# A change to a kernel

A Trainium2 kernel in raw Bass. Each change is traced through the code before it is run; then its result is given, and at the end why.

## The inputs

From the reference program:

~~~python
kernel_name = 'mk_recurrent_d1_jaxref_r8_56b3d5'
~~~

The reference program's inputs, by name, type and shape:

~~~text
L0_attn_inputs: float32 [16, 512, 128]
L0_attn_W_rkv: float32 [128, 384]
L0_attn_b_rkv: float32 [384]
L0_attn_W_o: float32 [128, 128]
L0_attn_b_o: float32 [128]
L0_attn_nu_log: float32 [128]
L0_attn_gamma_log: float32 [128]
L0_ffn_weight: float32 [128, 128]
L0_ffn_bias: float32 [128]
~~~

## The kernel

This version passes the check below.

~~~python
import concourse.bass as bass
from concourse import mybir
from contextlib import ExitStack
def build(nc, x_in, w_rkv, b_rkv, w_o, b_o, nu_log, gamma_log, w_ffn, b_ffn, out):
    f32, fp8 = mybir.dt.float32, mybir.dt.float8e4
    ALU, ACT, AX = mybir.AluOpType, mybir.ActivationFunctionType, mybir.AxisListType
    SEQS, L, D = x_in.shape
    P = 128
    TPP = L // P
    W = TPP * D
    GS = 4
    NG = SEQS // GS
    TILES = GS * TPP
    QB = 32
    BPS = W // QB
    BPW = D // QB
    FP6_MAX = 7.5
    EPS_LN, EPS_SCALE, EPS_DEN = 1e-5, 1e-30, 1e-6
    FP8_SHIFT = 64.0
    DEN_SCALE = 2.0 ** -32
    LN_EXP_SET, SILU_TANH_SET = 6, 18
    x_v = x_in.rearrange("s (p j) f -> p s (j f)", j=TPP)
    out_v = out.rearrange("s (p j) f -> p s (j f)", j=TPP)
    ctx = ExitStack()
    with ctx:
        def sb(name, shape, dt=f32):
            return ctx.enter_context(nc.sbuf_tensor(name, shape, dt))
        def ps(name):
            return ctx.enter_context(nc.psum_tensor(name, [P, W], f32))
        def sem(name):
            return ctx.enter_context(nc.semaphore(name))
        x_all = sb("x_all", [P, SEQS * W])
        xnT_all = sb("xnT_all", [P, SEQS * W])
        xdT_all = sb("xdT_all", [P, SEQS * W])
        stats = sb("stats", [P, TILES, 6])
        mean2 = sb("mean2", [P, TILES])
        negmean = sb("negmean", [P, TILES])
        mdiff = sb("mdiff", [P, TILES])
        m2 = sb("m2", [P, TILES])
        var = sb("var", [P, TILES])
        rstd = sb("rstd", [P, TILES])
        xn = sb("xn", [P, GS, W])
        absmax = sb("absmax", [P, GS * BPS])
        scale = sb("scale", [P, GS * BPS])
        iscale = sb("iscale", [P, GS * BPS])
        q = sb("q", [P, GS, W], fp8)
        xd = sb("xd", [P, GS, W])
        k = sb("k", [P, GS, W])
        kv = sb("kv", [P, GS, W])
        num = sb("num", [P, GS, W])
        den = sb("den", [P, GS, W])
        recept = sb("recept", [P, GS, W])
        gate = sb("gate", [P, GS, W])
        gated = sb("gated", [P, GS, W])
        wrkv_sb = sb("wrkv_sb", [P, 3 * D])
        wo_sb = sb("wo_sb", [P, D])
        wos_sb = sb("wos_sb", [P, D])
        wf_sb = sb("wf_sb", [P, D])
        wq = sb("wq", [P, D], fp8)
        wd = sb("wd", [P, D])
        wdT = sb("wdT", [P, D])
        wmax = sb("wmax", [P, BPW])
        wscale = sb("wscale", [P, BPW])
        wiscale = sb("wiscale", [P, BPW])
        ident = sb("ident", [P, P])
        cols = sb("cols", [P, 7])
        b_r, b_k, b_v, b_oc, b_f, nu, gl = (cols[:, c:c + 1] for c in range(7))
        half_br = sb("half_br", [P, 1])
        nu_gl = sb("nu_gl", [P, 1])
        exp_nu = sb("exp_nu", [P, 1])
        lam = sb("lam", [P, 1])
        gam1 = sb("gam1", [P, 1])
        gam = sb("gam", [P, 1])
        eps_ln_den = sb("eps_ln_den", [P, 1])
        minus_half = sb("minus_half", [P, TILES])
        xnT_ps, xdT_ps, k_ps, v_ps = ps("xnT_ps"), ps("xdT_ps"), ps("k_ps"), ps("v_ps")
        r_ps, z_ps, s_ps, o_ps = ps("r_ps"), ps("z_ps"), ps("s_ps"), ps("o_ps")
        w_loaded = sem("w_loaded")
        cols_loaded = sem("cols_loaded")
        ident_zero = sem("ident_zero")
        ident_ready = sem("ident_ready")
        consts_ready = sem("consts_ready")
        nu_gl_ready = sem("nu_gl_ready")
        exps_ready = sem("exps_ready")
        wd_ready = sem("wd_ready")
        wdT_done = sem("wdT_done")
        wdT_ready = sem("wdT_ready")
        wos_ready = sem("wos_ready")
        wchain = sem("wchain")
        act_chain = sem("act_chain")
        x_first = [sem(f"x_first{s}") for s in range(GS)]
        x_loaded = sem("x_loaded")
        stored = sem("stored")
        stats_done = sem("stats_done")
        moments = sem("moments")
        var_ready = sem("var_ready")
        rstd_ready = sem("rstd_ready")
        xn_ready = sem("xn_ready")
        absmax_ready = sem("absmax_ready")
        scale_ready = sem("scale_ready")
        iscale_ready = sem("iscale_ready")
        q_ready = sem("q_ready")
        xd_ready = sem("xd_ready")
        xnT_done = sem("xnT_done")
        xdT_done = sem("xdT_done")
        xnT_ready = sem("xnT_ready")
        xdT_ready = sem("xdT_ready")
        k_done = sem("k_done")
        v_done = sem("v_done")
        r_done = sem("r_done")
        z_done = sem("z_done")
        s_done = sem("s_done")
        o_done = sem("o_done")
        k_ready = sem("k_ready")
        kv_ready = sem("kv_ready")
        y2_ready = sem("y2_ready")
        y1_ready = sem("y1_ready")
        den_ready = sem("den_ready")
        num_ready = sem("num_ready")
        ln_ready = sem("ln_ready")
        inv_ready = sem("inv_ready")
        ratio_ready = sem("ratio_ready")
        recept_ready = sem("recept_ready")
        gate_ready = sem("gate_ready")
        mixed_ready = sem("mixed_ready")
        gated_ready = sem("gated_ready")
        result_ready = sem("result_ready")
        block = ctx.enter_context(nc.Block())
        def seq(g, s):
            return bass.ds(g * (GS * W) + s * W, W)
        def blocks(ap):
            return ap.rearrange("p (b i) -> p b i", i=QB)
        def spread(ap):
            n = ap.shape[1]
            return ap.rearrange("p (b i) -> p b i", i=1).to_broadcast([P, n, QB])
        @block.sync
        def _(sp):
            for s in range(GS):
                sp.dma_start(x_all[:, s * W:(s + 1) * W], x_v[:, s, :]).then_inc(x_first[s], 16)
            for g in range(1, NG):
                sp.dma_start(x_all[:, g * GS * W:(g + 1) * GS * W].rearrange("p (s n) -> p s n", s=GS),
                             x_v[:, g * GS:(g + 1) * GS, :]).then_inc(x_loaded, 16)
                sp.wait_ge(x_loaded, g * 16)
            with sp.Fori(0, NG) as g:
                for s in range(GS):
                    sp.wait_ge(result_ready, g * GS + (s + 1))
                    sp.dma_start(out_v[:, bass.ds(g * GS + s, 1), :].rearrange("p s n -> p (s n)"),
                                 x_all[:, seq(g, s)]).then_inc(stored, 16)
            sp.wait_ge(stored, SEQS * 16)
        @block.gpsimd
        def _(pool):
            nc.gpsimd.memset(ident[:, :], 0.0).then_inc(ident_zero, 1)
            nc.gpsimd.memset(minus_half[:, :], -0.5).then_inc(ident_zero, 1)
            pool.wait_ge(ident_zero, 2)
            nc.gpsimd.affine_select(out=ident[:, :], in_=ident[:, :], compare_op=ALU.not_equal, fill=1.0, base=0,
                                    pattern=[[-1, P]], channel_multiplier=1).then_inc(ident_ready, 1)
            def inv_std(g):
                pool.wait_ge(var_ready, g + 1)
                nc.gpsimd.tensor_tensor(rstd[:, :], var[:, :], minus_half[:, :], ALU.pow).then_inc(rstd_ready, 1)
            def dequantise(g):
                pool.wait_ge(ident_ready, 1)
                pool.wait_ge(q_ready, g + 1)
                nc.gpsimd.tensor_tensor(blocks(xd[:, :, :].rearrange("p s n -> p (s n)")),
                                        blocks(q[:, :, :].rearrange("p s n -> p (s n)")),
                                        spread(scale[:, :]), ALU.mult).then_inc(xd_ready, 1)
            def ratios(g):
                for s in range(GS):
                    pool.wait_ge(num_ready, g * GS + (s + 1))
                    pool.wait_ge(inv_ready, g * GS + (s + 1))
                    nc.gpsimd.tensor_tensor(num[:, s, :], num[:, s, :], den[:, s, :], ALU.mult)\
                        .then_inc(ratio_ready, 1)
            inv_std(0)
            dequantise(0)
            with pool.Fori(0, NG - 1) as g:
                inv_std(g + 1)
                ratios(g)
                dequantise(g + 1)
            ratios(NG - 1)
        @block.vector
        def _(dve):
            def statistics(g):
                for j in range(TILES):
                    if type(g) is int:
                        if j % TPP == 0:
                            dve.wait_ge(x_first[j // TPP], 16)
                    elif j == 0:
                        dve.wait_ge(x_loaded, g * 16)
                    ins = nc.vector.bn_stats(stats[:, j, :], x_all[:, bass.ds(g * (GS * W) + j * D, D)])
                ins.then_inc(stats_done, 1)
                dve.wait_ge(stats_done, g + 1)
                nc.vector.tensor_tensor(mdiff[:, :], stats[:, :, 1], stats[:, :, 4], ALU.subtract)\
                    .then_inc(moments, 1)
                nc.vector.tensor_tensor(m2[:, :], stats[:, :, 2], stats[:, :, 5], ALU.add).then_inc(moments, 1)
                nc.vector.tensor_tensor(mean2[:, :], stats[:, :, 1], stats[:, :, 4], ALU.add).then_inc(moments, 1)
                dve.wait_ge(moments, g * 5 + 1)
                nc.vector.scalar_tensor_tensor(mdiff[:, :], mdiff[:, :], D / 4.0, mdiff[:, :], ALU.mult, ALU.mult)\
                    .then_inc(moments, 1)
                dve.wait_ge(moments, g * 5 + 3)
                nc.vector.tensor_scalar(negmean[:, :], mean2[:, :], -0.5, None, ALU.mult)
                dve.wait_ge(moments, g * 5 + 4)
                nc.vector.tensor_tensor(m2[:, :], m2[:, :], mdiff[:, :], ALU.add).then_inc(moments, 1)
                dve.wait_ge(moments, g * 5 + 5)
                nc.vector.tensor_scalar(var[:, :], m2[:, :], 1.0 / D, EPS_LN, ALU.mult, ALU.add)\
                    .then_inc(var_ready, 1)
            def normalise(g):
                dve.wait_ge(rstd_ready, g + 1)
                for j in range(TILES):
                    c = j % TPP
                    nc.vector.tensor_scalar(xn[:, j // TPP, c * D:(c + 1) * D],
                                            x_all[:, bass.ds(g * (GS * W) + j * D, D)],
                                            negmean[:, j:j + 1], rstd[:, j:j + 1], ALU.add, ALU.mult)\
                        .then_inc(xn_ready, 1)
            def quantise(g):
                dve.wait_ge(xn_ready, (g + 1) * TILES)
                nc.vector.tensor_reduce(absmax[:, :], xn[:, :, :].rearrange("p s (b i) -> p (s b) i", i=QB), AX.X,
                                        ALU.max, apply_absolute_value=True).then_inc(absmax_ready, 1)
                dve.wait_ge(absmax_ready, g + 1)
                nc.vector.tensor_scalar(scale[:, :], absmax[:, :], FP8_SHIFT / FP6_MAX, FP8_SHIFT * EPS_SCALE,
                                        ALU.mult, ALU.max).then_inc(scale_ready, 1)
                dve.wait_ge(scale_ready, g + 1)
                nc.vector.reciprocal(iscale[:, :], scale[:, :]).then_inc(iscale_ready, 1)
                dve.wait_ge(x_first[0], 16)
                dve.wait_ge(iscale_ready, g + 1)
                for s in range(GS):
                    ins = nc.vector.tensor_tensor(blocks(q[:, s, :]), blocks(xn[:, s, :]),
                                            spread(iscale[:, s * BPS:(s + 1) * BPS]), ALU.mult, saturate=False)
                ins.then_inc(q_ready, 1)
            def mix(g, s):
                n = g * GS + (s + 1)
                dve.wait_ge(k_ready, n)
                dve.wait_ge(v_done, n)
                nc.vector.scalar_tensor_tensor(kv[:, s, :], v_ps[:, :], b_v, k[:, s, :], ALU.add, ALU.mult)\
                    .then_inc(kv_ready, 1)
                nc.vector.tensor_tensor_scan(den[:, s, :], lam[:, 0:1].to_broadcast([P, W]), k[:, s, :], 0.0,
                                             ALU.mult, ALU.add).then_inc(y2_ready, 1)
                dve.wait_ge(kv_ready, n)
                nc.vector.tensor_tensor_scan(num[:, s, :], lam[:, 0:1].to_broadcast([P, W]), kv[:, s, :], 0.0,
                                             ALU.mult, ALU.add).then_inc(y1_ready, 1)
                dve.wait_ge(y2_ready, n)
                nc.vector.scalar_tensor_tensor(den[:, s, :], k[:, s, :], gam[:, 0:1], den[:, s, :],
                                               ALU.mult, ALU.add).then_inc(den_ready, 1)
                dve.wait_ge(y1_ready, n)
                nc.vector.scalar_tensor_tensor(num[:, s, :], kv[:, s, :], gam[:, 0:1], num[:, s, :],
                                               ALU.mult, ALU.add).then_inc(num_ready, 1)
            def receive(g, s):
                n = g * GS + (s + 1)
                dve.wait_ge(recept_ready, n)
                dve.wait_ge(ratio_ready, n)
                nc.vector.scalar_tensor_tensor(num[:, s, :], recept[:, s, :], 1.0, num[:, s, :], ALU.add, ALU.mult)\
                    .then_inc(mixed_ready, 1)
            def gating(g, s):
                n = g * GS + (s + 1)
                dve.wait_ge(gate_ready, n)
                dve.wait_ge(s_done, n)
                nc.vector.scalar_tensor_tensor(gated[:, s, :], s_ps[:, :], b_oc, gate[:, s, :], ALU.add, ALU.mult)\
                    .then_inc(gated_ready, 1)
            def residual(g, s):
                dve.wait_ge(o_done, g * GS + (s + 1))
                nc.vector.tensor_tensor(x_all[:, seq(g, s)], o_ps[:, :], x_all[:, seq(g, s)], ALU.add)\
                    .then_inc(result_ready, 1)
            def gates(g):
                for i in range(GS + 2):
                    if i < GS:
                        receive(g, i)
                    if 0 <= i - 1 < GS:
                        gating(g, i - 1)
                    if 0 <= i - 2 < GS:
                        residual(g, i - 2)
            statistics(0)
            nc.vector.memset(eps_ln_den[:, :], EPS_DEN * DEN_SCALE).then_inc(consts_ready, 1)
            dve.wait_ge(cols_loaded, 7 * 16)
            nc.vector.tensor_tensor(nu_gl[:, :], nu, gl, ALU.add).then_inc(nu_gl_ready, 1)
            nc.vector.tensor_scalar(half_br[:, :], b_r, 0.5, None, ALU.mult).then_inc(consts_ready, 1)
            normalise(0)
            quantise(0)
            dve.wait_ge(exps_ready, 1)
            nc.vector.tensor_scalar(gam[:, :], gam1[:, :], -1.0, None, ALU.add).then_inc(consts_ready, 1)
            dve.wait_ge(w_loaded, 3 * 16)
            nc.vector.tensor_scalar(wos_sb[:, :], wo_sb[:, :], 0.5 * DEN_SCALE, None, ALU.mult)\
                .then_inc(wos_ready, 1)
            nc.vector.tensor_reduce(wmax[:, :], blocks(wf_sb[:, :]), AX.X, ALU.max, apply_absolute_value=True)\
                .then_inc(wchain, 1)
            dve.wait_ge(wchain, 1)
            nc.vector.tensor_scalar(wscale[:, :], wmax[:, :], FP8_SHIFT / FP6_MAX, FP8_SHIFT * EPS_SCALE,
                                    ALU.mult, ALU.max).then_inc(wchain, 1)
            dve.wait_ge(wchain, 2)
            nc.vector.reciprocal(wiscale[:, :], wscale[:, :]).then_inc(wchain, 1)
            dve.wait_ge(wchain, 3)
            nc.vector.tensor_tensor(blocks(wq[:, :]), blocks(wf_sb[:, :]), spread(wiscale[:, :]), ALU.mult, saturate=False)\
                .then_inc(wchain, 1)
            dve.wait_ge(wchain, 4)
            nc.vector.tensor_tensor(blocks(wd[:, :]), blocks(wq[:, :]), spread(wscale[:, :]), ALU.mult)\
                .then_inc(wd_ready, 1)
            dve.wait_ge(exps_ready, 2)
            dve.wait_ge(consts_ready, 3)
            with dve.Fori(0, NG - 1) as g:
                for s in range(GS):
                    mix(g, s)
                    if s == 1:
                        statistics(g + 1)
                normalise(g + 1)
                quantise(g + 1)
                gates(g)
            for s in range(GS):
                mix(NG - 1, s)
            gates(NG - 1)
        @block.scalar
        def _(act):
            def load_set(n):
                act.add_instruction(mybir.InstLoadActFuncSet(
                    name=nc.get_next_instruction_name(), engine=mybir.EngineType.Activation, act_func_set_id=n,
                    ins=[], outs=[]))
            for i, (dst, src) in enumerate((
                    (b_r, b_rkv[0:D]), (b_k, b_rkv[D:2 * D]), (b_v, b_rkv[2 * D:3 * D]), (b_oc, b_o), (b_f, b_ffn),
                    (nu, nu_log), (gl, gamma_log))):
                act.dma_start(dst, src.rearrange("(p a) -> p a", a=1)).then_inc(cols_loaded, 16)
            act.dma_start(wrkv_sb[:, :], w_rkv).then_inc(w_loaded, 16)
            act.dma_start(wo_sb[:, :], w_o).then_inc(w_loaded, 16)
            act.dma_start(wf_sb[:, :], w_ffn).then_inc(w_loaded, 16)
            load_set(LN_EXP_SET)
            act.wait_ge(nu_gl_ready, 1)
            nc.scalar.activation(gam1[:, :], nu_gl[:, :], ACT.Exp).then_inc(exps_ready, 1)
            nc.scalar.activation(exp_nu[:, :], nu, ACT.Exp).then_inc(act_chain, 1)
            act.wait_ge(act_chain, 1)
            nc.scalar.activation(lam[:, :], exp_nu[:, :], ACT.Exp, scale=-1.0).then_inc(exps_ready, 1)
            act.wait_ge(consts_ready, 2)
            def evacuate(g):
                for s in range(GS):
                    n = g * GS + (s + 1)
                    act.wait_ge(xnT_done, n)
                    nc.scalar.activation(xnT_all[:, seq(g, s)], xnT_ps[:, :], ACT.Copy).then_inc(xnT_ready, 1)
                    act.wait_ge(xdT_done, n)
                    nc.scalar.activation(xdT_all[:, seq(g, s)], xdT_ps[:, :], ACT.Copy).then_inc(xdT_ready, 1)
            def keys(g, s):
                act.wait_ge(k_done, g * GS + (s + 1))
                nc.scalar.activation(k[:, s, :], k_ps[:, :], ACT.Exp, bias=b_k).then_inc(k_ready, 1)
            def reciprocals(g, s):
                n = g * GS + (s + 1)
                act.wait_ge(den_ready, n)
                nc.scalar.activation(den[:, s, :], den[:, s, :], ACT.Ln, bias=eps_ln_den[:, 0:1], scale=DEN_SCALE)\
                    .then_inc(ln_ready, 1)
                act.wait_ge(ln_ready, n)
                nc.scalar.activation(den[:, s, :], den[:, s, :], ACT.Exp, scale=-1.0).then_inc(inv_ready, 1)
            def mix(g):
                for s in range(GS + 1):
                    if s < GS:
                        keys(g, s)
                    if s:
                        reciprocals(g, s - 1)
            def gates(g):
                load_set(SILU_TANH_SET)
                for s in range(GS):
                    n = g * GS + (s + 1)
                    act.wait_ge(r_done, n)
                    nc.scalar.activation(recept[:, s, :], r_ps[:, :], ACT.Tanh, bias=half_br[:, 0:1], scale=0.5)\
                        .then_inc(recept_ready, 1)
                    act.wait_ge(z_done, n)
                    nc.scalar.activation(gate[:, s, :], z_ps[:, :], ACT.Silu, bias=b_f).then_inc(gate_ready, 1)
            act.wait_ge(wdT_done, 1)
            nc.scalar.activation(wdT[:, :], o_ps[:, 0:D], ACT.Copy).then_inc(wdT_ready, 1)
            evacuate(0)
            with act.Fori(0, NG - 1) as g:
                mix(g)
                gates(g)
                evacuate(g + 1)
                load_set(LN_EXP_SET)
            mix(NG - 1)
            gates(NG - 1)
        @block.tensor
        def _(pe):
            def transposed(bank):
                return bank[:, :].rearrange("f (p j) -> f p j", j=TPP)
            def transposes(g):
                for s in range(GS):
                    n = g * GS + (s + 1)
                    pe.wait_ge(xn_ready, g * TILES + (s + 1) * TPP)
                    if s:
                        pe.wait_ge(xnT_ready, n - 1)
                    for j in range(TPP):
                        ins = nc.tensor.transpose(transposed(xnT_ps)[:, :, j], xn[:, s, j * D:(j + 1) * D], ident[:, :])
                    ins.then_inc(xnT_done, 1)
                    pe.wait_ge(xd_ready, g + 1)
                    if s:
                        pe.wait_ge(xdT_ready, n - 1)
                    for j in range(TPP):
                        ins = nc.tensor.transpose(transposed(xdT_ps)[:, :, j], xd[:, s, j * D:(j + 1) * D], ident[:, :])
                    ins.then_inc(xdT_done, 1)
            def keys_values(g, s):
                n = g * GS + (s + 1)
                pe.wait_ge(xnT_ready, n)
                if s:
                    pe.wait_ge(k_ready, n - 1)
                nc.tensor.matmul(k_ps[:, :], wrkv_sb[:, D:2 * D], xnT_all[:, seq(g, s)], start=True, stop=True)\
                    .then_inc(k_done, 1)
                if s:
                    pe.wait_ge(kv_ready, n - 1)
                nc.tensor.matmul(v_ps[:, :], wrkv_sb[:, 2 * D:3 * D], xnT_all[:, seq(g, s)], start=True, stop=True)\
                    .then_inc(v_done, 1)
            def gates_in(g, s):
                n = g * GS + (s + 1)
                if s:
                    pe.wait_ge(recept_ready, n - 1)
                nc.tensor.matmul(r_ps[:, :], wrkv_sb[:, 0:D], xnT_all[:, seq(g, s)], start=True, stop=True)\
                    .then_inc(r_done, 1)
                pe.wait_ge(xdT_ready, n)
                if s:
                    pe.wait_ge(gate_ready, n - 1)
                nc.tensor.matmul(z_ps[:, :], wdT[:, :], xdT_all[:, seq(g, s)], start=True, stop=True)\
                    .then_inc(z_done, 1)
            def project(g, s):
                n = g * GS + (s + 1)
                pe.wait_ge(mixed_ready, n)
                if s:
                    pe.wait_ge(gated_ready, n - 1)
                nc.tensor.matmul(s_ps[:, :], wos_sb[:, :], num[:, s, :], start=True, stop=True).then_inc(s_done, 1)
            def untranspose(g, s):
                n = g * GS + (s + 1)
                pe.wait_ge(gated_ready, n)
                if s:
                    pe.wait_ge(result_ready, n - 1)
                for j in range(TPP):
                    ins = nc.tensor.transpose(o_ps[:, j * D:(j + 1) * D],
                                              gated[:, s, :].rearrange("f (p j) -> f p j", j=TPP)[:, :, j], ident[:, :])
                ins.then_inc(o_done, 1)
            def gates_out(g):
                for s in range(GS + 1):
                    if s < GS:
                        project(g, s)
                    if s:
                        untranspose(g, s - 1)
            pe.wait_ge(ident_ready, 1)
            pe.wait_ge(wd_ready, 1)
            nc.tensor.transpose(o_ps[:, 0:D], wd[:, :], ident[:, :]).then_inc(wdT_done, 1)
            transposes(0)
            pe.wait_ge(w_loaded, 3 * 16)
            pe.wait_ge(wos_ready, 1)
            pe.wait_ge(wdT_ready, 1)
            with pe.Fori(0, NG - 1) as g:
                for s in range(GS):
                    keys_values(g, s)
                for s in range(GS):
                    gates_in(g, s)
                transposes(g + 1)
                gates_out(g)
            for s in range(GS):
                keys_values(NG - 1, s)
            for s in range(GS):
                gates_in(NG - 1, s)
            gates_out(NG - 1)
_INS = ["L0_attn_inputs", "L0_attn_W_rkv", "L0_attn_b_rkv", "L0_attn_W_o", "L0_attn_b_o", "L0_attn_nu_log",
        "L0_attn_gamma_log", "L0_ffn_weight", "L0_ffn_bias"]
_OUTS = [((16, 512, 128), "float32")]
def kernel(**inputs):
    import numpy as _np
    import concourse.bacc as _bacc
    from concourse import mybir as _mybir
    from concourse.bass_utils import run_bass_kernel_spmd as _run
    nc = _bacc.Bacc("TRN2", target_bir_lowering=False, num_devices=1)
    arrays, args = {}, []
    for name in _INS:
        a = _np.ascontiguousarray(inputs[name])
        arrays[f"in_{name}_dram"] = a
        args.append(nc.dram_tensor(f"in_{name}_dram", a.shape, _mybir.dt.from_np(a.dtype), kind="ExternalInput").ap())
    for i, (shape, dtype) in enumerate(_OUTS):
        dt = _mybir.dt.from_np(_np.dtype(dtype))
        args.append(nc.dram_tensor(f"out_{i}_dram", shape, dt, kind="ExternalOutput").ap())
    build(nc, *args)
    r = _run(nc, [arrays], core_ids=[0])
    got = tuple(r.results[0][f"out_{i}_dram"] for i in range(len(_OUTS)))
    return got[0]
~~~

## The check

Each version is built for the chip and then run in the instruction-level simulator with its race detector on. The run must end, and the outputs must be finite and agree with the reference within bounds. A version can fail by a data race, a semaphore race, a deadlock, NaN or inf, wrong values, a read of memory that it has not written, or a refusal by the build. The simulator fills memory that was never written with NaN and refuses most reads of bytes that still belong to an earlier tile.

## Change 1, to the kernel above

~~~diff
--- before.py
+++ after.py
@@ -39,6 +39,7 @@
         m2 = sb("m2", [P, TILES])
         var = sb("var", [P, TILES])
         rstd = sb("rstd", [P, TILES])
+        shift = sb("shift", [P, TILES])
         xn = sb("xn", [P, GS, W])
         absmax = sb("absmax", [P, GS * BPS])
         scale = sb("scale", [P, GS * BPS])
@@ -49,9 +50,9 @@
         kv = sb("kv", [P, GS, W])
         num = sb("num", [P, GS, W])
         den = sb("den", [P, GS, W])
+        mixed = sb("mixed", [P, GS, W])
         recept = sb("recept", [P, GS, W])
         gate = sb("gate", [P, GS, W])
-        gated = sb("gated", [P, GS, W])
         wrkv_sb = sb("wrkv_sb", [P, 3 * D])
         wo_sb = sb("wo_sb", [P, D])
         wos_sb = sb("wos_sb", [P, D])
@@ -95,6 +96,7 @@
         moments = sem("moments")
         var_ready = sem("var_ready")
         rstd_ready = sem("rstd_ready")
+        shift_ready = sem("shift_ready")
         xn_ready = sem("xn_ready")
         absmax_ready = sem("absmax_ready")
         scale_ready = sem("scale_ready")
@@ -157,30 +159,42 @@
             def inv_std(g):
                 pool.wait_ge(var_ready, g + 1)
                 nc.gpsimd.tensor_tensor(rstd[:, :], var[:, :], minus_half[:, :], ALU.pow).then_inc(rstd_ready, 1)
+                pool.wait_ge(rstd_ready, g + 1)
+                nc.gpsimd.tensor_tensor(shift[:, :], negmean[:, :], rstd[:, :], ALU.mult).then_inc(shift_ready, 1)
             def dequantise(g):
                 pool.wait_ge(ident_ready, 1)
                 pool.wait_ge(q_ready, g + 1)
                 nc.gpsimd.tensor_tensor(blocks(xd[:, :, :].rearrange("p s n -> p (s n)")),
                                         blocks(q[:, :, :].rearrange("p s n -> p (s n)")),
                                         spread(scale[:, :]), ALU.mult).then_inc(xd_ready, 1)
-            def ratios(g):
-                for s in range(GS):
-                    pool.wait_ge(num_ready, g * GS + (s + 1))
-                    pool.wait_ge(inv_ready, g * GS + (s + 1))
-                    nc.gpsimd.tensor_tensor(num[:, s, :], num[:, s, :], den[:, s, :], ALU.mult)\
-                        .then_inc(ratio_ready, 1)
+            def ratio(g, s, first=False):
+                n = g * GS + (s + 1)
+                pool.wait_ge(inv_ready, n)
+                pool.wait_ge(num_ready, n)
+                if not first:
+                    pool.wait_ge(s_done, n - GS)
+                nc.gpsimd.tensor_tensor(mixed[:, s, :], num[:, s, :], den[:, s, :], ALU.mult).then_inc(ratio_ready, 1)
+            def step(g, first=False, last=False):
+                if not last:
+                    inv_std(g + 1)
+                if not first:
+                    ratio(g - 1, GS - 1, first=type(g) is int and g == 1)
+                for s in range(GS - 1):
+                    ratio(g, s, first)
+                if not last:
+                    dequantise(g + 1)
             inv_std(0)
             dequantise(0)
-            with pool.Fori(0, NG - 1) as g:
-                inv_std(g + 1)
-                ratios(g)
-                dequantise(g + 1)
-            ratios(NG - 1)
+            step(0, first=True)
+            with pool.Fori(1, NG - 1) as g:
+                step(g)
+            step(NG - 1, last=True)
+            ratio(NG - 1, GS - 1)
         @block.vector
         def _(dve):
             def statistics(g):
                 for j in range(TILES):
-                    if type(g) is int:
+                    if type(g) is int and g == 0:
                         if j % TPP == 0:
                             dve.wait_ge(x_first[j // TPP], 16)
                     elif j == 0:
@@ -202,33 +216,30 @@
                 dve.wait_ge(moments, g * 5 + 5)
                 nc.vector.tensor_scalar(var[:, :], m2[:, :], 1.0 / D, EPS_LN, ALU.mult, ALU.add)\
                     .then_inc(var_ready, 1)
-            def normalise(g):
-                dve.wait_ge(rstd_ready, g + 1)
-                for j in range(TILES):
-                    c = j % TPP
-                    nc.vector.tensor_scalar(xn[:, j // TPP, c * D:(c + 1) * D],
-                                            x_all[:, bass.ds(g * (GS * W) + j * D, D)],
-                                            negmean[:, j:j + 1], rstd[:, j:j + 1], ALU.add, ALU.mult)\
-                        .then_inc(xn_ready, 1)
-            def quantise(g):
-                dve.wait_ge(xn_ready, (g + 1) * TILES)
-                nc.vector.tensor_reduce(absmax[:, :], xn[:, :, :].rearrange("p s (b i) -> p (s b) i", i=QB), AX.X,
-                                        ALU.max, apply_absolute_value=True).then_inc(absmax_ready, 1)
-                dve.wait_ge(absmax_ready, g + 1)
+            def block_maxima(g, s):
+                dve.wait_ge(xn_ready, g * GS + (s + 1))
+                nc.vector.tensor_reduce(absmax[:, s * BPS:(s + 1) * BPS], blocks(xn[:, s, :]), AX.X, ALU.max,
+                                        apply_absolute_value=True).then_inc(absmax_ready, 1)
+            def block_scales(g):
+                dve.wait_ge(absmax_ready, (g + 1) * GS)
                 nc.vector.tensor_scalar(scale[:, :], absmax[:, :], FP8_SHIFT / FP6_MAX, FP8_SHIFT * EPS_SCALE,
                                         ALU.mult, ALU.max).then_inc(scale_ready, 1)
+            def inverse_scales(g):
                 dve.wait_ge(scale_ready, g + 1)
                 nc.vector.reciprocal(iscale[:, :], scale[:, :]).then_inc(iscale_ready, 1)
+            def quantise(g):
                 dve.wait_ge(x_first[0], 16)
                 dve.wait_ge(iscale_ready, g + 1)
                 for s in range(GS):
                     ins = nc.vector.tensor_tensor(blocks(q[:, s, :]), blocks(xn[:, s, :]),
-                                            spread(iscale[:, s * BPS:(s + 1) * BPS]), ALU.mult, saturate=False)
+                                                  spread(iscale[:, s * BPS:(s + 1) * BPS]), ALU.mult, saturate=False)
                 ins.then_inc(q_ready, 1)
-            def mix(g, s):
+            def mix(g, s, first=False):
                 n = g * GS + (s + 1)
                 dve.wait_ge(k_ready, n)
                 dve.wait_ge(v_done, n)
+                if not first:
+                    dve.wait_ge(ratio_ready, n - GS)
                 nc.vector.scalar_tensor_tensor(kv[:, s, :], v_ps[:, :], b_v, k[:, s, :], ALU.add, ALU.mult)\
                     .then_inc(kv_ready, 1)
                 nc.vector.tensor_tensor_scan(den[:, s, :], lam[:, 0:1].to_broadcast([P, W]), k[:, s, :], 0.0,
@@ -246,33 +257,58 @@
                 n = g * GS + (s + 1)
                 dve.wait_ge(recept_ready, n)
                 dve.wait_ge(ratio_ready, n)
-                nc.vector.scalar_tensor_tensor(num[:, s, :], recept[:, s, :], 1.0, num[:, s, :], ALU.add, ALU.mult)\
+                nc.vector.scalar_tensor_tensor(mixed[:, s, :], recept[:, s, :], 1.0, mixed[:, s, :], ALU.add, ALU.mult)\
                     .then_inc(mixed_ready, 1)
             def gating(g, s):
                 n = g * GS + (s + 1)
                 dve.wait_ge(gate_ready, n)
                 dve.wait_ge(s_done, n)
-                nc.vector.scalar_tensor_tensor(gated[:, s, :], s_ps[:, :], b_oc, gate[:, s, :], ALU.add, ALU.mult)\
+                nc.vector.scalar_tensor_tensor(gate[:, s, :], s_ps[:, :], b_oc, gate[:, s, :], ALU.add, ALU.mult)\
                     .then_inc(gated_ready, 1)
             def residual(g, s):
                 dve.wait_ge(o_done, g * GS + (s + 1))
                 nc.vector.tensor_tensor(x_all[:, seq(g, s)], o_ps[:, :], x_all[:, seq(g, s)], ALU.add)\
                     .then_inc(result_ready, 1)
-            def gates(g):
-                for i in range(GS + 2):
-                    if i < GS:
-                        receive(g, i)
-                    if 0 <= i - 1 < GS:
-                        gating(g, i - 1)
-                    if 0 <= i - 2 < GS:
-                        residual(g, i - 2)
+            def step(g, first=False, last=False):
+                mix(g, 0, first)
+                if not last:
+                    statistics(g + 1)
+                if not first:
+                    receive(g - 1, 0)
+                mix(g, 1, first)
+                if not first:
+                    receive(g - 1, 1)
+                    gating(g - 1, 0)
+                mix(g, 2, first)
+                if not first:
+                    receive(g - 1, 2)
+                    residual(g - 1, 0)
+                    gating(g - 1, 1)
+                if not last:
+                    block_maxima(g + 1, 0)
+                    block_maxima(g + 1, 1)
+                mix(g, 3, first)
+                if not first:
+                    receive(g - 1, 3)
+                    residual(g - 1, 1)
+                    gating(g - 1, 2)
+                if not last:
+                    block_maxima(g + 1, 2)
+                    block_maxima(g + 1, 3)
+                    block_scales(g + 1)
+                if not first:
+                    residual(g - 1, 2)
+                    gating(g - 1, 3)
+                if not last:
+                    inverse_scales(g + 1)
+                    quantise(g + 1)
+                if not first:
+                    residual(g - 1, 3)
             statistics(0)
             nc.vector.memset(eps_ln_den[:, :], EPS_DEN * DEN_SCALE).then_inc(consts_ready, 1)
             dve.wait_ge(cols_loaded, 7 * 16)
             nc.vector.tensor_tensor(nu_gl[:, :], nu, gl, ALU.add).then_inc(nu_gl_ready, 1)
             nc.vector.tensor_scalar(half_br[:, :], b_r, 0.5, None, ALU.mult).then_inc(consts_ready, 1)
-            normalise(0)
-            quantise(0)
             dve.wait_ge(exps_ready, 1)
             nc.vector.tensor_scalar(gam[:, :], gam1[:, :], -1.0, None, ALU.add).then_inc(consts_ready, 1)
             dve.wait_ge(w_loaded, 3 * 16)
@@ -291,19 +327,24 @@
             dve.wait_ge(wchain, 4)
             nc.vector.tensor_tensor(blocks(wd[:, :]), blocks(wq[:, :]), spread(wscale[:, :]), ALU.mult)\
                 .then_inc(wd_ready, 1)
+            for s in range(GS):
+                block_maxima(0, s)
+            block_scales(0)
+            inverse_scales(0)
+            quantise(0)
             dve.wait_ge(exps_ready, 2)
             dve.wait_ge(consts_ready, 3)
-            with dve.Fori(0, NG - 1) as g:
-                for s in range(GS):
-                    mix(g, s)
-                    if s == 1:
-                        statistics(g + 1)
-                normalise(g + 1)
-                quantise(g + 1)
-                gates(g)
-            for s in range(GS):
-                mix(NG - 1, s)
-            gates(NG - 1)
+            step(0, first=True)
+            with dve.Fori(1, NG - 1) as g:
+                step(g)
+            step(NG - 1, last=True)
+            for i in range(GS + 2):
+                if i < GS:
+                    receive(NG - 1, i)
+                if 0 <= i - 1 < GS:
+                    gating(NG - 1, i - 1)
+                if 0 <= i - 2 < GS:
+                    residual(NG - 1, i - 2)
         @block.scalar
         def _(act):
             def load_set(n):
@@ -324,75 +365,109 @@
             act.wait_ge(act_chain, 1)
             nc.scalar.activation(lam[:, :], exp_nu[:, :], ACT.Exp, scale=-1.0).then_inc(exps_ready, 1)
             act.wait_ge(consts_ready, 2)
-            def evacuate(g):
-                for s in range(GS):
-                    n = g * GS + (s + 1)
-                    act.wait_ge(xnT_done, n)
-                    nc.scalar.activation(xnT_all[:, seq(g, s)], xnT_ps[:, :], ACT.Copy).then_inc(xnT_ready, 1)
-                    act.wait_ge(xdT_done, n)
-                    nc.scalar.activation(xdT_all[:, seq(g, s)], xdT_ps[:, :], ACT.Copy).then_inc(xdT_ready, 1)
+            def normalise(g, s):
+                act.wait_ge(shift_ready, g + 1)
+                for j in range(TPP):
+                    t = s * TPP + j
+                    ins = nc.scalar.activation(xn[:, s, j * D:(j + 1) * D],
+                                               x_all[:, bass.ds(g * (GS * W) + t * D, D)], ACT.Identity,
+                                               bias=shift[:, t:t + 1], scale=rstd[:, t:t + 1])
+                ins.then_inc(xn_ready, 1)
+            def copy_xnT(g, s):
+                act.wait_ge(xnT_done, g * GS + (s + 1))
+                nc.scalar.activation(xnT_all[:, seq(g, s)], xnT_ps[:, :], ACT.Copy).then_inc(xnT_ready, 1)
+            def copy_xdT(g, s):
+                act.wait_ge(xdT_done, g * GS + (s + 1))
+                nc.scalar.activation(xdT_all[:, seq(g, s)], xdT_ps[:, :], ACT.Copy).then_inc(xdT_ready, 1)
             def keys(g, s):
                 act.wait_ge(k_done, g * GS + (s + 1))
                 nc.scalar.activation(k[:, s, :], k_ps[:, :], ACT.Exp, bias=b_k).then_inc(k_ready, 1)
-            def reciprocals(g, s):
+            def reciprocal(g, s):
                 n = g * GS + (s + 1)
                 act.wait_ge(den_ready, n)
                 nc.scalar.activation(den[:, s, :], den[:, s, :], ACT.Ln, bias=eps_ln_den[:, 0:1], scale=DEN_SCALE)\
                     .then_inc(ln_ready, 1)
                 act.wait_ge(ln_ready, n)
                 nc.scalar.activation(den[:, s, :], den[:, s, :], ACT.Exp, scale=-1.0).then_inc(inv_ready, 1)
-            def mix(g):
-                for s in range(GS + 1):
-                    if s < GS:
-                        keys(g, s)
-                    if s:
-                        reciprocals(g, s - 1)
-            def gates(g):
-                load_set(SILU_TANH_SET)
+            def gates(g, s):
+                n = g * GS + (s + 1)
+                act.wait_ge(r_done, n)
+                nc.scalar.activation(recept[:, s, :], r_ps[:, :], ACT.Tanh, bias=half_br[:, 0:1], scale=0.5)\
+                    .then_inc(recept_ready, 1)
+                act.wait_ge(z_done, n)
+                nc.scalar.activation(gate[:, s, :], z_ps[:, :], ACT.Silu, bias=b_f).then_inc(gate_ready, 1)
+            def step(g, first=False, last=False):
+                if not first:
+                    load_set(SILU_TANH_SET)
                 for s in range(GS):
-                    n = g * GS + (s + 1)
-                    act.wait_ge(r_done, n)
-                    nc.scalar.activation(recept[:, s, :], r_ps[:, :], ACT.Tanh, bias=half_br[:, 0:1], scale=0.5)\
-                        .then_inc(recept_ready, 1)
-                    act.wait_ge(z_done, n)
-                    nc.scalar.activation(gate[:, s, :], z_ps[:, :], ACT.Silu, bias=b_f).then_inc(gate_ready, 1)
+                    if not first:
+                        gates(g - 1, s)
+                    copy_xdT(g, s)
+                if not first:
+                    load_set(LN_EXP_SET)
+                    reciprocal(g - 1, 3)
+                keys(g, 2)
+                reciprocal(g, 0)
+                if not last:
+                    for s in range(GS):
+                        normalise(g + 1, s)
+                reciprocal(g, 1)
+                keys(g, 3)
+                if not last:
+                    for s in range(GS):
+                        copy_xnT(g + 1, s)
+                    keys(g + 1, 0)
+                reciprocal(g, 2)
+                if not last:
+                    keys(g + 1, 1)
             act.wait_ge(wdT_done, 1)
             nc.scalar.activation(wdT[:, :], o_ps[:, 0:D], ACT.Copy).then_inc(wdT_ready, 1)
-            evacuate(0)
-            with act.Fori(0, NG - 1) as g:
-                mix(g)
-                gates(g)
-                evacuate(g + 1)
-                load_set(LN_EXP_SET)
-            mix(NG - 1)
-            gates(NG - 1)
+            for s in range(GS):
+                normalise(0, s)
+                if s:
+                    copy_xnT(0, s - 1)
+            keys(0, 0)
+            copy_xnT(0, GS - 1)
+            keys(0, 1)
+            step(0, first=True)
+            with act.Fori(1, NG - 1) as g:
+                step(g)
+            step(NG - 1, last=True)
+            reciprocal(NG - 1, GS - 1)
+            load_set(SILU_TANH_SET)
+            for s in range(GS):
+                gates(NG - 1, s)
         @block.tensor
         def _(pe):
             def transposed(bank):
                 return bank[:, :].rearrange("f (p j) -> f p j", j=TPP)
-            def transposes(g):
-                for s in range(GS):
-                    n = g * GS + (s + 1)
-                    pe.wait_ge(xn_ready, g * TILES + (s + 1) * TPP)
-                    if s:
-                        pe.wait_ge(xnT_ready, n - 1)
-                    for j in range(TPP):
-                        ins = nc.tensor.transpose(transposed(xnT_ps)[:, :, j], xn[:, s, j * D:(j + 1) * D], ident[:, :])
-                    ins.then_inc(xnT_done, 1)
-                    pe.wait_ge(xd_ready, g + 1)
-                    if s:
-                        pe.wait_ge(xdT_ready, n - 1)
-                    for j in range(TPP):
-                        ins = nc.tensor.transpose(transposed(xdT_ps)[:, :, j], xd[:, s, j * D:(j + 1) * D], ident[:, :])
-                    ins.then_inc(xdT_done, 1)
-            def keys_values(g, s):
+            def transpose_xn(g, s):
+                n = g * GS + (s + 1)
+                pe.wait_ge(xn_ready, n)
+                if type(n) is not int or n > 1:
+                    pe.wait_ge(xnT_ready, n - 1)
+                for j in range(TPP):
+                    ins = nc.tensor.transpose(transposed(xnT_ps)[:, :, j], xn[:, s, j * D:(j + 1) * D], ident[:, :])
+                ins.then_inc(xnT_done, 1)
+            def transpose_xd(g, s):
+                n = g * GS + (s + 1)
+                pe.wait_ge(xd_ready, g + 1)
+                if type(n) is not int or n > 1:
+                    pe.wait_ge(xdT_ready, n - 1)
+                for j in range(TPP):
+                    ins = nc.tensor.transpose(transposed(xdT_ps)[:, :, j], xd[:, s, j * D:(j + 1) * D], ident[:, :])
+                ins.then_inc(xdT_done, 1)
+            def keys(g, s):
                 n = g * GS + (s + 1)
                 pe.wait_ge(xnT_ready, n)
-                if s:
+                if type(n) is not int or n > 1:
                     pe.wait_ge(k_ready, n - 1)
                 nc.tensor.matmul(k_ps[:, :], wrkv_sb[:, D:2 * D], xnT_all[:, seq(g, s)], start=True, stop=True)\
                     .then_inc(k_done, 1)
-                if s:
+            def values(g, s):
+                n = g * GS + (s + 1)
+                pe.wait_ge(xnT_ready, n)
+                if type(n) is not int or n > 1:
                     pe.wait_ge(kv_ready, n - 1)
                 nc.tensor.matmul(v_ps[:, :], wrkv_sb[:, 2 * D:3 * D], xnT_all[:, seq(g, s)], start=True, stop=True)\
                     .then_inc(v_done, 1)
@@ -412,7 +487,7 @@
                 pe.wait_ge(mixed_ready, n)
                 if s:
                     pe.wait_ge(gated_ready, n - 1)
-                nc.tensor.matmul(s_ps[:, :], wos_sb[:, :], num[:, s, :], start=True, stop=True).then_inc(s_done, 1)
+                nc.tensor.matmul(s_ps[:, :], wos_sb[:, :], mixed[:, s, :], start=True, stop=True).then_inc(s_done, 1)
             def untranspose(g, s):
                 n = g * GS + (s + 1)
                 pe.wait_ge(gated_ready, n)
@@ -420,33 +495,68 @@
                     pe.wait_ge(result_ready, n - 1)
                 for j in range(TPP):
                     ins = nc.tensor.transpose(o_ps[:, j * D:(j + 1) * D],
-                                              gated[:, s, :].rearrange("f (p j) -> f p j", j=TPP)[:, :, j], ident[:, :])
+                                              gate[:, s, :].rearrange("f (p j) -> f p j", j=TPP)[:, :, j], ident[:, :])
                 ins.then_inc(o_done, 1)
-            def gates_out(g):
-                for s in range(GS + 1):
-                    if s < GS:
-                        project(g, s)
-                    if s:
-                        untranspose(g, s - 1)
+            def step(g, first=False, last=False):
+                for s in range(GS):
+                    if not first:
+                        gates_in(g - 1, s)
+                    if s == 0:
+                        values(g, 1)
+                    transpose_xd(g, s)
+                if not first:
+                    project(g - 1, 0)
+                keys(g, 2)
+                values(g, 2)
+                if not last:
+                    transpose_xn(g + 1, 0)
+                if not first:
+                    project(g - 1, 1)
+                    untranspose(g - 1, 0)
+                keys(g, 3)
+                values(g, 3)
+                if not last:
+                    transpose_xn(g + 1, 1)
+                    transpose_xn(g + 1, 2)
+                    transpose_xn(g + 1, 3)
+                if not first:
+                    project(g - 1, 2)
+                    untranspose(g - 1, 1)
+                if not last:
+                    keys(g + 1, 0)
+                    values(g + 1, 0)
+                if not first:
+                    project(g - 1, 3)
+                    untranspose(g - 1, 2)
+                if not last:
+                    keys(g + 1, 1)
+                if not first:
+                    untranspose(g - 1, 3)
             pe.wait_ge(ident_ready, 1)
             pe.wait_ge(wd_ready, 1)
             nc.tensor.transpose(o_ps[:, 0:D], wd[:, :], ident[:, :]).then_inc(wdT_done, 1)
-            transposes(0)
             pe.wait_ge(w_loaded, 3 * 16)
             pe.wait_ge(wos_ready, 1)
             pe.wait_ge(wdT_ready, 1)
-            with pe.Fori(0, NG - 1) as g:
-                for s in range(GS):
-                    keys_values(g, s)
-                for s in range(GS):
-                    gates_in(g, s)
-                transposes(g + 1)
-                gates_out(g)
             for s in range(GS):
-                keys_values(NG - 1, s)
-            for s in range(GS):
-                gates_in(NG - 1, s)
-            gates_out(NG - 1)
+                transpose_xn(0, s)
+                if s == 0:
+                    keys(0, 0)
+                    values(0, 0)
+            keys(0, 1)
+            step(0, first=True)
+            with pe.Fori(1, NG - 1) as g:
+                step(g)
+            step(NG - 1, last=True)
+            for s in range(GS + 1):
+                if s < GS:
+                    if s == 0:
+                        gates_in(NG - 1, s)
+                    if s + 1 < GS:
+                        gates_in(NG - 1, s + 1)
+                    project(NG - 1, s)
+                if s:
+                    untranspose(NG - 1, s - 1)
 _INS = ["L0_attn_inputs", "L0_attn_W_rkv", "L0_attn_b_rkv", "L0_attn_W_o", "L0_attn_b_o", "L0_attn_nu_log",
         "L0_attn_gamma_log", "L0_ffn_weight", "L0_ffn_bias"]
 _OUTS = [((16, 512, 128), "float32")]
~~~

### Trace

1. Hunks in order.
- `shift` [P,16] is added, `mixed` [P,4,512] replaces `gated`, and semaphore `shift_ready` is added.
- Pool: `inv_std` also forms `negmean*rstd`. `ratios` becomes `ratio`, which writes `mixed` and waits on `s_done`. `step` defers slot 3 to the next group.
- Vector: `normalise` leaves. `quantise` splits into `block_maxima`, `block_scales`, `inverse_scales` and `quantise`. `mix` waits on `ratio_ready`. `receive` works in `mixed`, `gating` in `gate`. `step` interleaves `mix` of group g with gates of g-1.
- Scalar: `normalise` by Identity, one `xn_ready` per sequence; the copies are split; the order is new.
- Tensor: `transpose_xn`, `transpose_xd`, `keys` and `values` are separate; the order is new; `project` reads `mixed`, `untranspose` reads `gate`.

2. Space and operands. `mixed` and `gated` are both 8 KiB, and `shift` adds 64 bytes, so space barely grows. The eight PSUM tensors are unchanged, one 2 KiB bank each. The Pool multiply takes three SBUF [P,16] operands. The Identity takes [P,1] bias and scale pointers; the Trainium skill says ACTIVATE computes `func(scale*in+bias)` and that identity is filler in every table set, so set 6 serves it. `absmax[:, s*16:(s+1)*16]` matches `blocks(xn[:, s, :])`, 16 blocks of 32.

3. Is `negmean` visible to Pool? Its write has no increment. Pool waits on `var_ready`, raised by a later Vector instruction on a strict FIFO, behind waits on `moments`. Vector order carries it. The Pool read of `rstd` has `pool.wait_ge(rstd_ready, g + 1)`. Scalar waits only on `shift_ready`, whose producer followed that wait, so `rstd` is covered as well.

4. Are `var`, `negmean`, `rstd`, `shift` overwritten too soon? `statistics(g+1)` follows `block_maxima(g,3)`, which waited `xn_ready` for (g,3), raised after every Scalar read of `rstd` and `shift` of g. `inv_std(g+1)` waits on that statistics. For g=0 the four maxima sit in the prologue before `step(0)`. Ordered.

5. Is `xn` overwritten early by `normalise(g+1)`? Its readers are Vector `quantise(g)` and PE `transpose_xn(g,s)`. `shift_ready` g+2 descends from `statistics(g+1)`, after `quantise(g)` on Vector. Scalar ran `copy_xnT(g,3)`, behind `xnT_done`, in the previous step. Input arrival: `statistics(1)` now has int g=1, and `type(g) is int and g == 0` sends it to `x_loaded` 16; the loop waits 32 and 48. All four `x_first` waits remain in `statistics(0)`.

6. `scale`, `q`, `xd`. Vector rewrites `scale` in `block_scales(g+1)` after maxima of g+1, hence after Scalar's `normalise(g+1)`, which follows `copy_xdT(g,3)`, hence the transposes of `xd` and Pool's `dequantise(g)`. The same chain protects `q` and, through `q_ready`, `xd`.

7. `k`, `den`, `num`. `keys(g+1,0)` on Scalar comes after `reciprocal(g,0)`, which waited `den_ready`, the last reader of `k[:,0]`. `keys(g+1,1)` follows `reciprocal(g,1)`; slots 2 and 3 follow `reciprocal(g,2)` and `reciprocal(g,3)`. `mix(g,s)` writes `den` and `num` after `ratio_ready` n-4, Pool's read of both.

8. `mixed`, `gate`, `recept`. `ratio(g,s)` waits `s_done` n-4, so the old projection has finished. For slot 3 in the first loop trip, g is not a Python int, so `first` is False and the wait is for (1-1)*4+4-4 = 0, met at once; `mixed[:,3]` has no earlier user. `gates(g-1,s)` writes `recept` and `gate` after `r_done` and `z_done`, whose matmuls come after PE's `project(g-2,3)` and `untranspose(g-2,3)`. The skill states MATMULs complete in program order, and `project` needed `mixed_ready`. Old readers are done.

9. PSUM reuse where `if s:` skips a wait. r_ps: `gates_in(g,0)` follows `project(g-1,3)`, whose `mixed_ready` implies `recept_ready`. z_ps and s_ps: `untranspose(g-1,3)` waited `gated_ready`. o_ps: `untranspose(g,0)` waits `gated_ready`, raised by a Vector instruction after `residual(g-1,3)`. k_ps, v_ps, xnT_ps and xdT_ps wait on n-1 even at s=0; only n=1 skips. No bank overlap is left.

10. Does the prologue deadlock? Vector reaches `wd_ready` before needing `xn_ready`. PE raises `wdT_done`; Scalar copies, then `normalise(0,0)`, `normalise(0,1)`, `copy_xnT(0,0)`. PE does `transpose_xn(0,0)`, then `keys(0,0)` on `xnT_ready` 1 and `values(0,0)`, and continues. `keys(0,1)` needs `k_ready` 1, issued before `copy_xnT(0,3)`, which needs only transposes already free. `values(0,1)` needs `kv_ready` 1 from `mix(0,0)`, after `quantise(0)`. No cycle.

11. Middle trip, g=1. Vector `mix(1,0)` needs `k_ready` 5, `v_done` 5 and `ratio_ready` 1, all from step 0. PE's `values(1,1)` needs `kv_ready` 5; the xd transposes and gates advance with Scalar. `project(0,0)` needs `receive(0,0)`. `keys(1,2)` needs `k_ready` 6 from step 0. Scalar's `reciprocal(0,3)` needs `den_ready` 4. Then `normalise(2,*)` needs `statistics(2)`, issued after `mix(1,0)`. PE `transpose_xn(2,0)` then frees `project(0,1)`, `untranspose(0,0)`, hence `residual(0,0)` and `gating(0,1)`.

12. Still g=1: `mix(1,3)` needs `ratio_ready` 4, Pool's first ratio in this step, and `keys(1,3)`, behind `reciprocal(1,1)`. PE's later transposes need the copies after `keys(1,3)`. `project(0,2)` needs `gated_ready` 2; `untranspose(0,1)` needs `result_ready` 1. `values(2,0)` needs `kv_ready` 8, and `project(0,3)` needs `gated_ready` 3. Vector's `gating(0,3)` precedes `quantise(2)`, which Pool's dequantise awaits. Pool's `ratio(1,2)` needs `s_done` 3, already supplied by `project(0,2)`. Each edge points back.

13. Last trip and tail. `step(3, last=True)` leaves `ratio(3,3)` and `reciprocal(3,3)`, both issued afterwards. PE issues `gates_in(3,s+1)` before `project(3,s)`, so Vector's `receive(3,i)` before `gating(3,i-1)` can run. `residual(3,3)` raises `result_ready` to 16, matching the store loop.

14. Values and tables. `x*rstd + negmean*rstd` equals the old form up to rounding; a rare quantisation flip is possible. Tanh and Silu stand between `load_set(SILU_TANH_SET)` and `load_set(LN_EXP_SET)`; every Exp and Ln follows the latter. Each counter has one incrementing engine, and `xn_ready` now counts 4 per group, matched by both consumers.

15. Weighing: no fault was found. The riskiest access is Pool writing `mixed[:, s, :]` over a projected slot, closed by `pool.wait_ge(s_done, n - GS)`; next is o_ps reuse, closed by Vector order before `gated_ready`. Residual risks are rounding and builder limits on loop expressions. The forecast is a pass.

Verdict before the run: it passes the check (chance of passing: 88 in 100).

### Result

The version passed the check.

## Why change 1 passed

A near version failed with a data race:

~~~text
RaceCondition: Single-core race (core 0)
READ(x_all) without proper synchronization with prior op WRITE(x_all) that updates x_loaded to 16, but this READ only waited on x_loaded >= 0. The prior op is SDMA packets on HWDGE queue of SP (qSPDynamicHW) engines 0,1,2,3,4,5,6,7,8,9,10,11,12,13,14,15 (#4 on engine 0).
Prior Instruction I-56 :  SP DMACopy out=[dt.float32@x_all_set+2048:[[8192, 128], [512, 4], [1, 512]]] in=[dt.float32@in_L0_attn_inputs_dram_set+262144:[[512, 128], [65536, 4], [1, 512]]] queue=qSPDynamicHW mode=Copy oob_is_err=True cce_op=AluOpType.bypass single_packet=False ant_dge_precooked=True  update:S[x_loaded]+=16
[cut]
~~~

From that version to this one:

~~~diff
--- before.py
+++ after.py
@@ -195,5 +195,5 @@
             def statistics(g):
                 for j in range(TILES):
-                    if type(g) is int:
+                    if type(g) is int and g == 0:
                         if j % TPP == 0:
                             dve.wait_ge(x_first[j // TPP], 16)
~~~

The easiest place to break was the peeled first step. `step(0, first=True)` calls `statistics(g + 1)`, so `statistics` now gets the Python integer 1. In the kernel before the change the only integer call was `statistics(0)`; group 1 came from the loop, whose index is not an int, and so took `dve.wait_ge(x_loaded, g * 16)`. That call form was the protection there.

This version keeps it with `if type(g) is int and g == 0:`. Group 1 falls to `elif j == 0` and waits for 16.

The near version has `if type(g) is int:`. There `statistics(1)` waits on `x_first`, whose four loads fill only the first 2048 elements per partition. The message's write is I-56 at `x_all_set+2048`, which is `GS * W` = 4 × 512, the start of group 1. It raises `x_loaded` to 16, while the reader "only waited on x_loaded >= 0". The reader is not named; likely it is the `bn_stats` of that call.

The rule comes from the message, and the Trainium skill agrees: a DMA's data has landed only at its full increment of 16, so unless something else orders the reader after that load, as `shift_ready` does for Scalar's `normalise`, the reader must wait on that DMA's own semaphore.

The trace in hindsight. The forecast was right. Step 5 decided it: it saw that `statistics(1)` now gets an int, quoted `type(g) is int and g == 0`, and found waits of 16, then 32 and 48. Step 15 nevertheless named `mixed` reuse as the riskiest access, not this guard.

No step's conclusion proved false here. Step 5's list of the readers of `xn` leaves out `block_maxima(g, s)`; Vector runs it before `quantise(g)`, so the same order covers it. Recounted: slot 3's first wait is 4 - 4 = 0, `values(2,0)` needs `kv_ready` 8, and `result_ready` ends at 16.

For the checker, the pass settles the doubts over the deadlock orders of steps 10 to 13, the rounding in step 14 and the loop expressions in step 15. Step 3's claim that Vector order covers the `negmean` write, which has no increment, is not run on a chip.

To carry over. When a loop's first trip is peeled into straight code, check every branch on `type(g) is int`: the peeled call may pass an integer for a later group and take the first group's semaphore, which does not cover that group's load.
